# A change to a kernel

A Trainium2 kernel in raw Bass. Each change is traced through the code before it is run; then its result is given, and at the end why.

## The inputs

From the reference program:

~~~python
kernel_name = 'mk_rec_standalone_d1_rec_r8_c379e7'
_drawn_inputs = setup_inputs
def setup_inputs(seed: int=0):
    np.random.seed(seed)
    _w = jnp.asarray
    def _rec_inputs():
        import jax
        import jax.numpy as jnp
        _rk = jax.random.key(seed)
        r_x = -0.000292821 + 1.00034 * jax.random.normal(jax.random.fold_in(_rk, 1), (512, 64, 32), jnp.float32)
        return r_x
    r_x = _rec_inputs()
    def _L0_rec_setup():
        import jax, jax.numpy as jnp
        import numpy as np
        B, F, E = (256, 64, 32)
        H1, H2 = (64, 64)
        def _cin_layer(x0, hidden, W, b, n_fields, h_prev):
            Wr = W.reshape(W.shape[0], n_fields, h_prev)
            z = jnp.einsum('ofh,bef,beh->boe', Wr, x0, hidden) + b[:, None]
            return jax.nn.relu(z)
        key = jax.random.key(seed)
        k_x, k_w1, k_b1, k_w2, k_b2 = jax.random.split(key, 5)
        x = jax.random.normal(k_x, (B, F, E), dtype=jnp.float32)
        lim1 = float(np.sqrt(6.0 / (F * F + 2 * H1)))
        W1 = jax.random.uniform(k_w1, (2 * H1, F * F), jnp.float32, -lim1, lim1)
        b1 = jnp.zeros((2 * H1,), jnp.float32)
        lim2 = float(np.sqrt(6.0 / (F * H1 + H2)))
        W2 = jax.random.uniform(k_w2, (H2, F * H1), jnp.float32, -lim2, lim2)
        b2 = jnp.zeros((H2,), jnp.float32)
        return {'x': x, 'W1': W1, 'b1': b1, 'W2': W2, 'b2': b2}
    _L0_rec_all = _L0_rec_setup()
    _L0_rec_in = {k: v for k, v in _L0_rec_all.items() if k in ('W1', 'b1', 'W2', 'b2')}
    del _L0_rec_all
    return {'r_x': r_x, 'L0_rec_W1': _L0_rec_in['W1'], 'L0_rec_b1': _L0_rec_in['b1'], 'L0_rec_W2': _L0_rec_in['W2'], 'L0_rec_b2': _L0_rec_in['b2']}
def setup_inputs(seed=0):
    import zlib
    import numpy as np
    out = dict(_drawn_inputs(seed))
    spreads = {'L0_rec_b1': (0.0, 0.1), 'L0_rec_b2': (0.0, 0.1)}
    factors = {}
    for name, (base, spread) in spreads.items():
        noise = np.random.default_rng([zlib.crc32(name.encode()), seed]).standard_normal(out[name].shape)
        drawn = base * np.exp(spread * noise) if base else spread * noise
        out[name] = jnp.asarray(drawn.astype(out[name].dtype))
    for name, factor in factors.items():
        out[name] = (out[name] * factor).astype(out[name].dtype)
    return out
~~~

## The kernel

This version passes the check below.

~~~python
import concourse.bass as bass
from concourse import mybir
from contextlib import ExitStack
F = 64
O1, O2 = 128, 64
E = 32
W = 512
BT = W // E
NT = 8
NC1, NC2 = 2, 4
K1 = NC1 * NT
SLOTS = 3
NS = 6
PAIR = 2
X_RING, H_RING, L_RING = 3, 6, 6
G = 4
KW = NS * PAIR
HG = NT // G
NB = (NC2 - 1) * HG
NP = HG
RING = 3
STEP = 1 + NB
PE_1 = [("h", 0), ("h", 1), ("l", 0), ("w", 0), ("l", 1), ("h", 2), ("l", 2), ("h", 3), ("l", 3), ("h", 4),
        ("h", 5), ("l", 4), ("l", 5), ("far", 0)]
PE_FIRST = [("h", 0), ("h", 1), ("l", 0), ("l", 1), ("h", 2), ("h", 3), ("l", 2), ("l", 3), ("h", 4), ("h", 5),
            ("l", 4), ("w", 0), ("l", 5), ("far", 0)]
PE_2 = [("b", 0), ("b", 1), ("p", 0), ("b", 2), ("b", 3), ("p", 1), ("b", 4), ("b", 5)]
DVE_ORDER = [("x", 3), ("w", 0), ("x", 4), ("b", 0), ("join", 0), ("x", 5), ("b", 1), ("b", 2), ("sums", 0),
             ("next x", 0), ("next far", 0), ("b", 3), ("next x", 1), ("b", 4), ("next x", 2), ("b", 5)]
ACT_ORDER = [("h", 3), ("h", 4), ("take z2", 0), ("h", 5), ("next v", 0), ("relu z2", 0), ("take z1", 0), ("next h", 0), ("next far", 0),
             ("load v", 0), ("turn", 1), ("next h", 1), ("turn", 2), ("next h", 2), ("turn", 3)]
X_FIRST = 3
W1_PARTS = [(0, 2), (2, 6), (6, KW), (KW, K1 + 1)]
R_PARTS = [(0, 2), (2, 4), (4, NT)]
def build(nc, turned, dup, w1, w1_swapped, w2, parity, b1, b2, out_direct, out_second):
    f32 = mybir.dt.float32
    f32r = mybir.dt.float32r
    ALU = mybir.AluOpType
    ACT = mybir.ActivationFunctionType
    AX = mybir.AxisListType
    tiles = turned.shape[0]
    LOOPS = (tiles - 2) // SLOTS
    assert 1 + SLOTS * LOOPS == tiles - 1
    assert SLOTS * STEP % RING == 0 and SLOTS * NS % X_RING == 0 and NS % H_RING == 0 and NS % L_RING == 0
    ctx = ExitStack()
    with ctx:
        def sb(name, shape, dtype=f32):
            return ctx.enter_context(nc.sbuf_tensor(name, shape, dtype))
        def pb(name, shape):
            return ctx.enter_context(nc.psum_tensor(name, shape, f32))
        def sem(name):
            return ctx.enter_context(nc.semaphore(name))
        R = sb("R", [128, SLOTS, NT, W])
        V = sb("V", [128, NC1, W])
        w1_hi = sb("w1_hi", [128, KW, O1], f32r)
        w1_lo = sb("w1_lo", [128, KW, O1], f32r)
        w1_whole = sb("w1_whole", [128, K1 + 1 - KW, O1])
        w1_far_hi = sb("w1_far_hi", [64, O1], f32r)
        w1_far_r = sb("w1_far_r", [64, O1])
        w1_far = sb("w1_far", [64, O1], f32r)
        w2_sb = sb("w2_sb", [128, NC2 * NT, O2])
        parity_sb = sb("parity_sb", [128, 2])
        b1_sb = sb("b1_sb", [O1, 1])
        b2_sb = sb("b2_sb", [2 * O2, 1])
        x1 = sb("x1", [128, X_RING, PAIR, W])
        x1_hi = sb("x1_hi", [128, H_RING, PAIR, W], f32r)
        x1_lo = sb("x1_lo", [128, L_RING, PAIR, W], f32r)
        z = sb("z", [128, RING, G, W])
        zp = sb("zp", [128, NP, G, W])
        far = sb("far", [64, W])
        far_hi = sb("far_hi", [64, W], f32r)
        far_lo = sb("far_lo", [64, W], f32r)
        hid = sb("hid", [128, W])
        Hd = sb("Hd", [128, SLOTS, W])
        low_half = sb("low_half", [128, W])
        joined = sb("joined", [128, W])
        rows = sb("rows", [128, W])
        sums = sb("sums", [128, tiles + 1, BT])
        Vp = pb("Vp", [128, NC1, W])
        Hp = pb("Hp", [128, NC2 - 1, W])
        acc1 = pb("acc1", [O1, W])
        acc2 = pb("acc2", [2 * O2, W])
        z_flat = z[:].rearrange("p r g w -> p (r g w)")
        w1_raw = z_flat[:, 0:(K1 + 1) * O1].rearrange("p (k o) -> p k o", o=O1)
        w1_other = z_flat[:, (K1 + 1) * O1:2 * (K1 + 1) * O1].rearrange("p (k o) -> p k o", o=O1)
        b1_loaded = sem("b1_loaded")
        w1_loaded = [sem(f"w1_loaded{i}") for i in range(len(W1_PARTS))]
        w2_loaded = sem("w2_loaded")
        w1_summed = sem("w1_summed")
        w1_rounded = sem("w1_rounded")
        w1_ready = sem("w1_ready")
        r_loaded = [sem(f"r_loaded{s}") for s in range(SLOTS)]
        first_loaded = [sem(f"first_loaded{i}") for i in range(len(R_PARTS) - 1)] + [r_loaded[0]]
        v_loaded = sem("v_loaded")
        v_ready = sem("v_ready")
        h_ready = sem("h_ready")
        hid_ready = sem("hid_ready")
        hd_loaded = sem("hd_loaded")
        direct_ready = sem("direct_ready")
        low_half_ready = sem("low_half_ready")
        joined_ready = sem("joined_ready")
        second_ready = sem("second_ready")
        rows_summed = sem("rows_summed")
        far_made = sem("far_made")
        far_hi_made = sem("far_hi_made")
        far_lo_made = sem("far_lo_made")
        w1_far_ready = sem("w1_far_ready")
        z_made = sem("z_made")
        z_used = sem("z_used")
        x_made = sem("x_made")
        hi_made = sem("hi_made")
        hi_used = sem("hi_used")
        lo_made = sem("lo_made")
        lo_used = sem("lo_used")
        zp_made = sem("zp_made")
        zp_used = sem("zp_used")
        z1_done = sem("z1_done")
        stored = sem("stored")
        block = ctx.enter_context(nc.Block())
        def times(n, k, count, more=0):
            return n * (SLOTS * count) + (k * count + more)
        def tile(n, k):
            return times(n, k, 1)
        def is_first(n, k):
            return isinstance(n, int) and (n, k) == (0, 0)
        def is_last(n, k):
            return isinstance(n, int) and tile(n, k) == tiles - 1
        def rounds(n, k):
            return n + k // SLOTS + 1
        def w_group(n, k):
            return 0 if is_first(n, k) else times(n, k, STEP, 1 - STEP)
        def b_group(n, k, b):
            return times(n, k, STEP, (1 if is_last(n, k) else 2) + b)
        def buffer(group, k, *more):
            return group(0, k, *more) % RING
        def exists(n, k):
            return not isinstance(n, int) or tile(n, k) < tiles
        def steps(engine, step, loops=LOOPS):
            step(0, 0)
            with engine.Fori(0, loops) as n:
                for k in range(1, 1 + SLOTS):
                    step(n, k)
            for n in range(loops, LOOPS):
                for k in range(1, 1 + SLOTS):
                    step(n, k)
        @block.sync
        def _(sp):
            def load(n, k):
                s = k % SLOTS
                sp.dma_start(R[:, s, :, :],
                             bass.AP(tensor=turned.tensor, offset=times(n, k, 156 * W),
                                     ap=[[W, 128], [4 * W, NT], [1, W]])).then_inc(r_loaded[s], 16)
            def reload(n, k):
                sp.wait_ge(z_used, b_group(n, k - SLOTS, NB))
                load(n, k)
            def load_w1(part):
                first, end = W1_PARTS[part]
                for raw, source in ((w1_raw, w1), (w1_other, w1_swapped)):
                    sp.dma_start(raw[:, first:end, :], source[:, first:end, :]).then_inc(w1_loaded[part], 16)
            def load_first(part):
                t, end = R_PARTS[part]
                sp.dma_start(R[:, 0, t:end, :],
                             bass.AP(tensor=turned.tensor, offset=4 * t * W,
                                     ap=[[W, 128], [4 * W, end - t], [1, W]])).then_inc(first_loaded[part], 16)
            sp.dma_start(parity_sb[:], parity).then_inc(w1_loaded[0], 16)
            load_w1(0)
            load_first(0)
            load_first(1)
            load_w1(1)
            load_first(2)
            load_w1(2)
            load_w1(3)
            sp.dma_start(b1_sb[:], b1).then_inc(b1_loaded, 16)
            sp.wait_ge(hi_made, 3)
            load(0, 1)
            sp.dma_start(w2_sb[:], w2).then_inc(w2_loaded, 16)
            sp.dma_start(b2_sb[:], b2).then_inc(w2_loaded, 16)
            load(0, 2)
            loads = (tiles - SLOTS) // SLOTS
            with sp.Fori(1, 1 + loads) as n:
                for k in range(SLOTS):
                    reload(n, k)
            for k in range((tiles - SLOTS) % SLOTS):
                reload(1 + loads, k)
            sp.wait_ge(rows_summed, tiles)
            sp.dma_start(out_direct, sums[0:64, 0:tiles, :]).then_inc(stored, 16)
            sp.wait_ge(rows_summed, tiles + 1)
            sp.dma_start(out_second, sums[64:128, 1:tiles + 1, :]).then_inc(stored, 16)
            sp.wait_ge(stored, 32)
        @block.scalar
        def _(act):
            def load_v(n, k):
                if not is_first(n, k):
                    act.wait_ge(v_ready, tile(n, k))
                    act.wait_ge(far_made, tile(n, k))
                act.dma_start(V[:], bass.AP(tensor=dup.tensor, offset=times(n, k, 160 * W),
                                            ap=[[W, 128], [32 * W, NC1], [1, W]])).then_inc(v_loaded, 16)
            def copy_v(n, k):
                act.wait_ge(v_loaded, times(n, k + 1, 16))
                if not is_first(n, k):
                    act.wait_ge(x_made, times(n, k, NS))
                    act.wait_ge(z_made, 1 if isinstance(n, int) and k == 1 else times(n, k - 1, STEP, 2 - STEP))
                nc.scalar.activation(Vp[:], V[:], ACT.Copy).then_inc(v_ready, 1)
            def turn_h(n, k, c):
                if c == 1:
                    act.wait_ge(hd_loaded, times(n, k + 1, 32))
                if not is_first(n, k):
                    act.wait_ge(z_made, b_group(n, k - 1, c * HG))
                size = 64 if c == 2 else 32
                for q in range(0, 128, size):
                    to = (q + 32 * c) % 128
                    last = nc.scalar.activation(Hp[to:to + size, c - 1, :], Hd[q:q + size, k % SLOTS, :], ACT.Copy)
                last.then_inc(h_ready, 1)
            def high_part(n, k, s):
                act.wait_ge(x_made, times(n, k, NS, s + 1))
                if not is_first(n, k):
                    act.wait_ge(hi_used, times(n, k, NS, s + 1 - H_RING))
                nc.scalar.activation(x1_hi[:, s % H_RING, :, :], x1[:, (k * NS + s) % X_RING, :, :],
                                     ACT.Copy).then_inc(hi_made, 1)
            def take_z1(n, k):
                act.wait_ge(z1_done, tile(n, k + 1))
                if not is_first(n, k):
                    act.wait_ge(hd_loaded, times(n, k, 32))
                nc.scalar.activation(hid[64:128, :], acc1[64:128, :], ACT.Relu,
                                     bias=b1_sb[64:128, :]).then_inc(hid_ready, 1)
                if not is_first(n, k):
                    act.wait_ge(rows_summed, tile(n, k))
                nc.scalar.activation(rows[0:64, :], acc1[0:64, :], ACT.Relu,
                                     bias=b1_sb[0:64, :]).then_inc(direct_ready, 1)
                act.wait_ge(hid_ready, tile(n, k + 1))
                for r in range(2):
                    act.dma_start(Hd[r::2, k % SLOTS, :], hid[64:128, :]).then_inc(hd_loaded, 16)
            def far_high_part(n, k):
                act.wait_ge(far_made, tile(n, k + 1))
                if not is_first(n, k):
                    act.wait_ge(z1_done, tile(n, k))
                nc.scalar.activation(far_hi[:], far[:], ACT.Copy).then_inc(far_hi_made, 1)
            def take_z2(n, k):
                act.wait_ge(z_used, b_group(n, k, NB))
                nc.scalar.activation(low_half[64:128, :], acc2[0:64, :], ACT.Copy).then_inc(low_half_ready, 1)
            def relu_z2(n, k):
                act.wait_ge(joined_ready, tile(n, k + 1))
                act.wait_ge(rows_summed, tile(n, k + 1))
                nc.scalar.activation(rows[64:128, :], joined[64:128, :], ACT.Relu,
                                     bias=b2_sb[64:128, :]).then_inc(second_ready, 1)
            def step(n, k):
                for what, number in ACT_ORDER:
                    if what == "h" and not is_first(n, k):
                        high_part(n, k + 1, number)
                    if what == "next h" and exists(n, k + 2):
                        high_part(n, k + 2, number)
                    if what == "next v" and exists(n, k + 2):
                        copy_v(n, k + 2)
                    if what == "take z1":
                        take_z1(n, k + 1)
                    if what == "load v" and exists(n, k + 3):
                        load_v(n, k + 3)
                    if what == "next far" and exists(n, k + 2):
                        far_high_part(n, k + 2)
                    if what == "take z2" and not is_first(n, k):
                        take_z2(n, k - 1)
                    if what == "relu z2" and not is_first(n, k):
                        relu_z2(n, k - 1)
                    if what == "turn":
                        turn_h(n, k + 1, number)
            def round_w1(part):
                act.wait_ge(w1_summed, part + 1)
                if part == len(W1_PARTS) - 1:
                    nc.scalar.activation(w1_far_hi[:], w1_whole[0:64, K1 - KW, :], ACT.Copy).then_inc(w1_rounded, 1)
                else:
                    some = slice(*W1_PARTS[part])
                    nc.scalar.activation(w1_hi[:, some, :], w1_raw[:, some, :], ACT.Copy).then_inc(w1_rounded, 1)
            load_v(0, 0)
            copy_v(0, 0)
            round_w1(0)
            high_part(0, 0, 0)
            high_part(0, 0, 1)
            load_v(0, 1)
            round_w1(1)
            high_part(0, 0, 2)
            high_part(0, 0, 3)
            round_w1(2)
            high_part(0, 0, 4)
            round_w1(3)
            high_part(0, 0, 5)
            far_high_part(0, 0)
            act.wait_ge(b1_loaded, 16)
            copy_v(0, 1)
            for s in range(X_FIRST):
                high_part(0, 1, s)
            take_z1(0, 0)
            high_part(0, 1, 3)
            far_high_part(0, 1)
            turn_h(0, 0, 1)
            load_v(0, 2)
            high_part(0, 1, 4)
            turn_h(0, 0, 2)
            high_part(0, 1, 5)
            turn_h(0, 0, 3)
            act.wait_ge(w2_loaded, 32)
            steps(act, step, LOOPS - 1)
            n, k = LOOPS, 1
            take_z2(n, k - 1)
            relu_z2(n, k - 1)
            take_z2(n, k)
            relu_z2(n, k)
        @block.vector
        def _(dve):
            def v_copy(c, count):
                return Vp[:, NC1 - 1 - c, :].unsqueeze(1).to_broadcast([128, count, W])
            def split_products(n, k, s):
                if s == 0:
                    dve.wait_ge(v_ready, tile(n, k + 1))
                if is_first(n, k) and s * PAIR in (0, 2, 4):
                    dve.wait_ge(first_loaded[s], 16)
                elif not is_first(n, k) and s == 0:
                    dve.wait_ge(r_loaded[k % SLOTS], 16 * rounds(n, k))
                if not is_first(n, k) or s >= X_RING:
                    dve.wait_ge(lo_made, times(n, k, NS, s + 1 - X_RING))
                c, t = divmod(s * PAIR, NT)
                nc.vector.tensor_tensor(x1[:, (k * NS + s) % X_RING, :, :], v_copy(c, PAIR),
                                        R[:, k % SLOTS, t:t + PAIR, :], ALU.mult).then_inc(x_made, 1)
            def whole_products(n, k):
                if not is_first(n, k):
                    free = w_group(n, k) - RING + 1
                    if not isinstance(n, int) or free > 0:
                        dve.wait_ge(z_used, free)
                c, t = divmod(KW, NT)
                nc.vector.tensor_tensor(z[:, buffer(w_group, k), :, :], v_copy(c, G),
                                        R[:, k % SLOTS, t:t + G, :], ALU.mult).then_inc(z_made, 1)
            def layer2_products(n, k, b):
                c, half = divmod(b, HG)
                if half == 0:
                    dve.wait_ge(h_ready, times(n, k, NC2 - 1, c + 1))
                if not is_first(n, k) or b_group(n, k, b) >= RING:
                    dve.wait_ge(z_used, b_group(n, k, b) - RING + 1)
                nc.vector.tensor_tensor(z[:, (b_group(0, k, b) - (1 if is_last(n, k) else 0)) % RING, :, :],
                                        Hp[:, c, :].unsqueeze(1).to_broadcast([128, G, W]),
                                        R[:, k % SLOTS, half * G:(half + 1) * G, :], ALU.mult).then_inc(z_made, 1)
            def far_products(n, k):
                if not is_first(n, k):
                    dve.wait_ge(far_lo_made, tile(n, k))
                nc.vector.tensor_tensor(far[:], Vp[0:64, NC1 - 1, :], V[64:128, NC1 - 1, :],
                                        ALU.mult).then_inc(far_made, 1)
            def join_z2(n, k):
                dve.wait_ge(low_half_ready, tile(n, k + 1))
                if not is_first(n, k):
                    dve.wait_ge(second_ready, tile(n, k))
                nc.vector.tensor_tensor(joined[64:128, :], acc2[64:128, :], low_half[64:128, :],
                                        ALU.add).then_inc(joined_ready, 1)
            def sum_rows(n, k, part):
                nc.vector.tensor_reduce(sums[part, bass.ds(tile(n, k), 1), :].rearrange("p o b -> p (o b)"),
                                        rows[part, :].rearrange("p (b e) -> p b e", e=E),
                                        AX.X, ALU.add).then_inc(rows_summed, 1)
            def step(n, k):
                for what, number in DVE_ORDER:
                    if what == "x" and not is_last(n, k):
                        split_products(n, k + 1, number)
                    if what == "next x" and exists(n, k + 2):
                        split_products(n, k + 2, number)
                    if what == "w" and not is_last(n, k):
                        whole_products(n, k + 1)
                    if what == "b":
                        layer2_products(n, k, number)
                    if what == "next far" and exists(n, k + 2):
                        far_products(n, k + 2)
                    if what == "join" and not is_first(n, k):
                        join_z2(n, k - 1)
                    if what == "sums":
                        dve.wait_ge(direct_ready, tile(n, k + 1))
                        if not is_first(n, k):
                            dve.wait_ge(second_ready, tile(n, k))
                        sum_rows(n, k, slice(0, 64 if is_first(n, k) else 128))
            def sum_w1(part):
                first, end = W1_PARTS[part]
                dve.wait_ge(w1_loaded[part], 48 if part == 0 else 32)
                if part == 0:
                    nc.vector.scalar_tensor_tensor(out=w1_raw[:, 0, :], in0=w1_other[:, 0, :],
                                                   scalar=parity_sb[:, 0:1], in1=w1_raw[:, 0, :],
                                                   op0=ALU.mult, op1=ALU.add)
                    first = 1
                to = w1_whole[:] if part == len(W1_PARTS) - 1 else w1_raw[:, first:end, :]
                nc.vector.tensor_tensor(to, w1_raw[:, first:end, :], w1_other[:, first:end, :],
                                        ALU.add).then_inc(w1_summed, 1)
            def low_w1(part):
                dve.wait_ge(w1_rounded, part + 1)
                dve.wait_ge(w1_summed, part + 1)
                some = slice(*W1_PARTS[part])
                nc.vector.tensor_tensor(w1_lo[:, some, :], w1_raw[:, some, :], w1_hi[:, some, :].bitcast(f32),
                                        ALU.subtract).then_inc(w1_ready, 1)
            sum_w1(0)
            split_products(0, 0, 0)
            low_w1(0)
            split_products(0, 0, 1)
            far_products(0, 0)
            sum_w1(1)
            low_w1(1)
            split_products(0, 0, 2)
            split_products(0, 0, 3)
            sum_w1(2)
            low_w1(2)
            split_products(0, 0, 4)
            sum_w1(3)
            dve.wait_ge(w1_summed, 4)
            dve.wait_ge(w1_ready, 3)
            split_products(0, 0, 5)
            whole_products(0, 0)
            nc.vector.tensor_scalar(w1_far_r[:], w1_whole[0:64, K1 - KW, :], parity_sb[0:64, 0:1], None,
                                    ALU.mult).then_inc(w1_far_ready, 1)
            dve.wait_ge(w1_rounded, len(W1_PARTS))
            dve.wait_ge(w1_far_ready, 1)
            nc.vector.scalar_tensor_tensor(out=w1_far[:], in0=w1_far_hi[:].bitcast(f32), scalar=parity_sb[0:64, 1:2],
                                           in1=w1_far_r[:], op0=ALU.mult, op1=ALU.add).then_inc(w1_far_ready, 1)
            for s in range(X_FIRST):
                split_products(0, 1, s)
            far_products(0, 1)
            steps(dve, step, LOOPS - 1)
            step(LOOPS, 1)
            join_z2(LOOPS, 1)
            dve.wait_ge(second_ready, tiles)
            sum_rows(LOOPS, 2, slice(64, 128))
        @block.gpsimd
        def _(pool):
            def far_low_part(n, k):
                pool.wait_ge(far_hi_made, tile(n, k + 1))
                nc.gpsimd.tensor_tensor(far_lo[:], far[:], far_hi[:].bitcast(f32), ALU.subtract).then_inc(far_lo_made, 1)
            def low_part(n, k, s):
                pool.wait_ge(hi_made, times(n, k, NS, s + 1))
                if not is_first(n, k):
                    pool.wait_ge(lo_used, times(n, k, NS, s + 1 - L_RING))
                nc.gpsimd.tensor_tensor(x1_lo[:, s % L_RING, :, :], x1[:, (k * NS + s) % X_RING, :, :],
                                        x1_hi[:, s % H_RING, :, :].bitcast(f32), ALU.subtract).then_inc(lo_made, 1)
            def layer2(n, k):
                s = k % SLOTS
                pool.wait_ge(r_loaded[s], 16 * rounds(n, k))
                pool.wait_ge(hd_loaded, times(n, k + 1, 32))
                for g in range(NP):
                    if not is_first(n, k):
                        pool.wait_ge(zp_used, times(n, k - 1, NP, g + 1))
                    nc.gpsimd.tensor_tensor(
                        zp[:, g, :, :], Hd[:, s, :].unsqueeze(1).to_broadcast([128, G, W]),
                        R[:, s, g * G:(g + 1) * G, :], ALU.mult).then_inc(zp_made, 1)
            def layer1(n, k):
                for s in range(NS):
                    low_part(n, k, s)
                far_low_part(n, k)
            def step(n, k):
                layer1(n, k + 1)
                layer2(n, k)
            layer1(0, 0)
            steps(pool, step)
            layer2(LOOPS, 1)
        @block.tensor
        def _(pe):
            def layer1(n, k):
                if not is_first(n, k):
                    pe.wait_ge(direct_ready, tile(n, k))
                order = PE_FIRST if is_first(n, k) else PE_1
                for at, (what, number) in enumerate(order):
                    first, final = at == 0, at == len(order) - 1
                    if what == "h":
                        if is_first(n, k):
                            pe.wait_ge(w1_ready, [number * PAIR < end for _, end in W1_PARTS].index(True) + 1)
                        pe.wait_ge(hi_made, times(n, k, NS, number + 1))
                        for g in range(PAIR):
                            for w1_part in (w1_hi, w1_lo):
                                last = nc.tensor.matmul(acc1[:], w1_part[:, number * PAIR + g, :],
                                                        x1_hi[:, number % H_RING, g, :],
                                                        start=first and g == 0 and w1_part is w1_hi, stop=False)
                        last.then_inc(hi_used, 1)
                    if what == "l":
                        pe.wait_ge(lo_made, times(n, k, NS, number + 1))
                        for g in range(PAIR):
                            last = nc.tensor.matmul(acc1[:], w1_hi[:, number * PAIR + g, :],
                                                    x1_lo[:, number % L_RING, g, :],
                                                    start=False, stop=final and g == PAIR - 1)
                        last.then_inc(lo_used, 1)
                    if what == "w":
                        if is_first(n, k):
                            pe.wait_ge(w1_summed, len(W1_PARTS))
                        pe.wait_ge(z_made, 1 if is_first(n, k) else times(n, k, STEP, 2 - STEP))
                        for g in range(G):
                            last = nc.tensor.matmul(acc1[:], w1_whole[:, g, :], z[:, buffer(w_group, k), g, :],
                                                    start=False, stop=False)
                        last.then_inc(z_used, 1)
                    if what == "far":
                        pe.wait_ge(far_lo_made, tile(n, k + 1))
                        if is_first(n, k):
                            pe.wait_ge(w1_far_ready, 2)
                        nc.tensor.matmul(acc1[:], w1_far[:], far_hi[:], start=False, stop=False)
                        nc.tensor.matmul(acc1[:], w1_far[:], far_lo[:], start=False, stop=final).then_inc(z1_done, 1)
            def contract2(kt, g, products, first, final):
                half = g % 2
                return nc.tensor.matmul(acc2[half * O2:(half + 1) * O2, :], w2_sb[:, kt + g, :], products[:, g, :],
                                        start=first and g < 2, stop=final and g >= G - 2)
            def layer2(n, k):
                if not is_first(n, k):
                    pe.wait_ge(joined_ready, tile(n, k))
                for at, (what, number) in enumerate(PE_2):
                    first, final = at == 0, at == len(PE_2) - 1
                    if what == "b":
                        pe.wait_ge(z_made, b_group(n, k, number + 1))
                        for g in range(G):
                            last = contract2(NT + number * G, g,
                                             z[:, (b_group(0, k, number) - (1 if is_last(n, k) else 0)) % RING, :, :],
                                             first, final)
                        last.then_inc(z_used, 1)
                    if what == "p":
                        pe.wait_ge(zp_made, times(n, k, NP, number + 1))
                        for g in range(G):
                            last = contract2(number * G, g, zp[:, number, :, :], False, False)
                        last.then_inc(zp_used, 1)
            def step(n, k):
                layer1(n, k + 1)
                layer2(n, k)
            layer1(0, 0)
            pe.wait_ge(w2_loaded, 32)
            steps(pe, step)
            layer2(LOOPS, 1)
def kernel(r_x, L0_rec_W1, L0_rec_b1, L0_rec_W2, L0_rec_b2):
    import numpy as np
    import concourse.bacc as bacc
    from concourse import mybir
    from concourse.bass_utils import run_bass_kernel_spmd as run
    x = np.asarray(r_x)
    tiles = x.shape[0] // BT
    xt = x.reshape(tiles, BT, F, E).transpose(0, 2, 1, 3).reshape(tiles, F, W)
    row = np.arange(128 + 4 * (NT - 1))
    turned = np.ascontiguousarray(xt[:, (row // 2 + row % 2) % F, :])
    dup = np.ascontiguousarray(xt[:, ((np.arange(160) - 32) // 2) % F, :])
    i, r = np.arange(128) // 2, np.arange(128) % 2
    t = np.arange(NT)
    f = (i[:, None] + 2 * t[None, :] + r[:, None]) % F
    h = (i[:, None] - 16 * np.arange(NC2)[None, :]) % F
    ff = np.broadcast_to(f[:, None, :], (128, NC2, NT)).reshape(128, NC2 * NT)
    hh = np.broadcast_to(h[:, :, None], (128, NC2, NT)).reshape(128, NC2 * NT)
    w2 = np.asarray(L0_rec_W2).reshape(O2, F, F)
    w2 = np.ascontiguousarray(w2[:, ff, hh].transpose(1, 2, 0))
    near = i % 32
    f1 = np.concatenate([ff[:, :NC1 * NT], near[:, None]], axis=1)
    h1 = np.concatenate([hh[:, :NC1 * NT], near[:, None] + 32], axis=1)
    w1 = np.asarray(L0_rec_W1).reshape(O1, F, F)
    w1a = np.ascontiguousarray(w1[:, f1, h1].transpose(1, 2, 0))
    w1b = np.ascontiguousarray(w1[:, h1, f1].transpose(1, 2, 0))
    arrays = {
        "turned": turned, "dup": dup, "w1": w1a, "w1_swapped": w1b, "w2": w2,
        "parity": np.stack([r, 1 - 2 * r], axis=1).astype(np.float32),
        "b1": np.asarray(L0_rec_b1).reshape(O1, 1).copy(),
        "b2": np.tile(np.asarray(L0_rec_b2).reshape(O2, 1), (2, 1)),
    }
    nc = bacc.Bacc("TRN2", target_bir_lowering=False, num_devices=1)
    f32 = mybir.dt.float32
    args = [nc.dram_tensor(name, a.shape, f32, kind="ExternalInput").ap() for name, a in arrays.items()]
    out_direct = nc.dram_tensor("out_direct", (O2, tiles, BT), f32, kind="ExternalOutput").ap()
    out_second = nc.dram_tensor("out_second", (O2, tiles, BT), f32, kind="ExternalOutput").ap()
    build(nc, *args, out_direct, out_second)
    result = run(nc, [arrays], core_ids=[0]).results[0]
    direct = result["out_direct"].reshape(O2, tiles * BT)
    second = result["out_second"].reshape(O2, tiles * BT)
    return np.ascontiguousarray(np.concatenate([direct, second], axis=0).T)
~~~

## The check

Each version is built for the chip and then run in the instruction-level simulator with its race detector on. The run must end, and the outputs must be finite and agree with the reference within bounds. A version can fail by a data race, a semaphore race, a deadlock, NaN or inf, wrong values, a read of memory that it has not written, or a refusal by the build. The simulator fills memory that was never written with NaN and refuses most reads of bytes that still belong to an earlier tile.

## Change 1, to the kernel above

~~~diff
--- before.py
+++ after.py
@@ -10,24 +10,27 @@
 NC1, NC2 = 2, 4
 K1 = NC1 * NT
 SLOTS = 3
-NS = 6
+NS = 7
 PAIR = 2
-X_RING, H_RING, L_RING = 3, 6, 6
+X_RING = 3
+PART_BUFFER = [0, 1, 2, 3, 4, 5, 2]
+KW = NS * PAIR
+GW = K1 - KW
 G = 4
-KW = NS * PAIR
 HG = NT // G
 NB = (NC2 - 1) * HG
 NP = HG
 RING = 3
 STEP = 1 + NB
 PE_1 = [("h", 0), ("h", 1), ("l", 0), ("w", 0), ("l", 1), ("h", 2), ("l", 2), ("h", 3), ("l", 3), ("h", 4),
-        ("h", 5), ("l", 4), ("l", 5), ("far", 0)]
+        ("l", 4), ("h", 5), ("l", 5), ("h", 6), ("l", 6), ("far", 0)]
 PE_FIRST = [("h", 0), ("h", 1), ("l", 0), ("l", 1), ("h", 2), ("h", 3), ("l", 2), ("l", 3), ("h", 4), ("h", 5),
-            ("l", 4), ("w", 0), ("l", 5), ("far", 0)]
+            ("l", 4), ("w", 0), ("l", 5), ("h", 6), ("l", 6), ("far", 0)]
 PE_2 = [("b", 0), ("b", 1), ("p", 0), ("b", 2), ("b", 3), ("p", 1), ("b", 4), ("b", 5)]
-DVE_ORDER = [("x", 3), ("w", 0), ("x", 4), ("b", 0), ("join", 0), ("x", 5), ("b", 1), ("b", 2), ("sums", 0),
-             ("next x", 0), ("next far", 0), ("b", 3), ("next x", 1), ("b", 4), ("next x", 2), ("b", 5)]
-ACT_ORDER = [("h", 3), ("h", 4), ("take z2", 0), ("h", 5), ("next v", 0), ("relu z2", 0), ("take z1", 0), ("next h", 0), ("next far", 0),
+DVE_ORDER = [("x", 3), ("w", 0), ("x", 4), ("b", 0), ("join", 0), ("x", 5), ("b", 1), ("x", 6), ("b", 2),
+             ("sums", 0), ("next x", 0), ("next far", 0), ("b", 3), ("next x", 1), ("next far low", 0),
+             ("b", 4), ("next x", 2), ("b", 5)]
+ACT_ORDER = [("h", 3), ("h", 4), ("take z2", 0), ("h", 5), ("h", 6), ("next v", 0), ("relu z2", 0), ("take z1", 0), ("next h", 0), ("next far", 0),
              ("load v", 0), ("turn", 1), ("next h", 1), ("turn", 2), ("next h", 2), ("turn", 3)]
 X_FIRST = 3
 W1_PARTS = [(0, 2), (2, 6), (6, KW), (KW, K1 + 1)]
@@ -41,7 +44,7 @@
     tiles = turned.shape[0]
     LOOPS = (tiles - 2) // SLOTS
     assert 1 + SLOTS * LOOPS == tiles - 1
-    assert SLOTS * STEP % RING == 0 and SLOTS * NS % X_RING == 0 and NS % H_RING == 0 and NS % L_RING == 0
+    assert SLOTS * STEP % RING == 0 and SLOTS * NS % X_RING == 0
     ctx = ExitStack()
     with ctx:
         def sb(name, shape, dtype=f32):
@@ -63,11 +66,10 @@
         b1_sb = sb("b1_sb", [O1, 1])
         b2_sb = sb("b2_sb", [2 * O2, 1])
         x1 = sb("x1", [128, X_RING, PAIR, W])
-        x1_hi = sb("x1_hi", [128, H_RING, PAIR, W], f32r)
-        x1_lo = sb("x1_lo", [128, L_RING, PAIR, W], f32r)
+        x1_hi = sb("x1_hi", [128, max(PART_BUFFER) + 1, PAIR, W], f32r)
+        x1_lo = sb("x1_lo", [128, max(PART_BUFFER) + 1, PAIR, W], f32r)
         z = sb("z", [128, RING, G, W])
         zp = sb("zp", [128, NP, G, W])
-        far = sb("far", [64, W])
         far_hi = sb("far_hi", [64, W], f32r)
         far_lo = sb("far_lo", [64, W], f32r)
         hid = sb("hid", [128, W])
@@ -78,6 +80,7 @@
         sums = sb("sums", [128, tiles + 1, BT])
         Vp = pb("Vp", [128, NC1, W])
         Hp = pb("Hp", [128, NC2 - 1, W])
+        far = pb("far", [64, W])
         acc1 = pb("acc1", [O1, W])
         acc2 = pb("acc2", [2 * O2, W])
         z_flat = z[:].rearrange("p r g w -> p (r g w)")
@@ -133,6 +136,9 @@
             return times(n, k, STEP, (1 if is_last(n, k) else 2) + b)
         def buffer(group, k, *more):
             return group(0, k, *more) % RING
+        def freed(n, k, s):
+            before = [i for i in range(s - NS, s) if PART_BUFFER[i % NS] == PART_BUFFER[s]][-1]
+            return 0 if is_first(n, k) and before < 0 else times(n, k, NS, before + 1)
         def exists(n, k):
             return not isinstance(n, int) or tile(n, k) < tiles
         def steps(engine, step, loops=LOOPS):
@@ -213,9 +219,10 @@
                 last.then_inc(h_ready, 1)
             def high_part(n, k, s):
                 act.wait_ge(x_made, times(n, k, NS, s + 1))
-                if not is_first(n, k):
-                    act.wait_ge(hi_used, times(n, k, NS, s + 1 - H_RING))
-                nc.scalar.activation(x1_hi[:, s % H_RING, :, :], x1[:, (k * NS + s) % X_RING, :, :],
+                free = freed(n, k, s)
+                if not isinstance(free, int) or free > 0:
+                    act.wait_ge(hi_used, free)
+                nc.scalar.activation(x1_hi[:, PART_BUFFER[s], :, :], x1[:, (k * NS + s) % X_RING, :, :],
                                      ACT.Copy).then_inc(hi_made, 1)
             def take_z1(n, k):
                 act.wait_ge(z1_done, tile(n, k + 1))
@@ -283,6 +290,7 @@
             high_part(0, 0, 4)
             round_w1(3)
             high_part(0, 0, 5)
+            high_part(0, 0, 6)
             far_high_part(0, 0)
             act.wait_ge(b1_loaded, 16)
             copy_v(0, 1)
@@ -296,6 +304,7 @@
             high_part(0, 1, 4)
             turn_h(0, 0, 2)
             high_part(0, 1, 5)
+            high_part(0, 1, 6)
             turn_h(0, 0, 3)
             act.wait_ge(w2_loaded, 32)
             steps(act, step, LOOPS - 1)
@@ -326,8 +335,8 @@
                     if not isinstance(n, int) or free > 0:
                         dve.wait_ge(z_used, free)
                 c, t = divmod(KW, NT)
-                nc.vector.tensor_tensor(z[:, buffer(w_group, k), :, :], v_copy(c, G),
-                                        R[:, k % SLOTS, t:t + G, :], ALU.mult).then_inc(z_made, 1)
+                nc.vector.tensor_tensor(z[:, buffer(w_group, k), 0:GW, :], v_copy(c, GW),
+                                        R[:, k % SLOTS, t:t + GW, :], ALU.mult).then_inc(z_made, 1)
             def layer2_products(n, k, b):
                 c, half = divmod(b, HG)
                 if half == 0:
@@ -342,6 +351,9 @@
                     dve.wait_ge(far_lo_made, tile(n, k))
                 nc.vector.tensor_tensor(far[:], Vp[0:64, NC1 - 1, :], V[64:128, NC1 - 1, :],
                                         ALU.mult).then_inc(far_made, 1)
+            def far_low_part(n, k):
+                dve.wait_ge(far_hi_made, tile(n, k + 1))
+                nc.vector.tensor_tensor(far_lo[:], far[:], far_hi[:].bitcast(f32), ALU.subtract).then_inc(far_lo_made, 1)
             def join_z2(n, k):
                 dve.wait_ge(low_half_ready, tile(n, k + 1))
                 if not is_first(n, k):
@@ -355,7 +367,8 @@
             def step(n, k):
                 for what, number in DVE_ORDER:
                     if what == "x" and not is_last(n, k):
-                        split_products(n, k + 1, number)
+                        if not (is_first(n, k) and number == X_FIRST):
+                            split_products(n, k + 1, number)
                     if what == "next x" and exists(n, k + 2):
                         split_products(n, k + 2, number)
                     if what == "w" and not is_last(n, k):
@@ -364,6 +377,8 @@
                         layer2_products(n, k, number)
                     if what == "next far" and exists(n, k + 2):
                         far_products(n, k + 2)
+                    if what == "next far low" and exists(n, k + 2):
+                        far_low_part(n, k + 2)
                     if what == "join" and not is_first(n, k):
                         join_z2(n, k - 1)
                     if what == "sums":
@@ -404,6 +419,7 @@
             dve.wait_ge(w1_summed, 4)
             dve.wait_ge(w1_ready, 3)
             split_products(0, 0, 5)
+            split_products(0, 0, 6)
             whole_products(0, 0)
             nc.vector.tensor_scalar(w1_far_r[:], w1_whole[0:64, K1 - KW, :], parity_sb[0:64, 0:1], None,
                                     ALU.mult).then_inc(w1_far_ready, 1)
@@ -411,9 +427,13 @@
             dve.wait_ge(w1_far_ready, 1)
             nc.vector.scalar_tensor_tensor(out=w1_far[:], in0=w1_far_hi[:].bitcast(f32), scalar=parity_sb[0:64, 1:2],
                                            in1=w1_far_r[:], op0=ALU.mult, op1=ALU.add).then_inc(w1_far_ready, 1)
-            for s in range(X_FIRST):
+            split_products(0, 1, 0)
+            far_low_part(0, 0)
+            for s in range(1, X_FIRST):
                 split_products(0, 1, s)
             far_products(0, 1)
+            split_products(0, 1, X_FIRST)
+            far_low_part(0, 1)
             steps(dve, step, LOOPS - 1)
             step(LOOPS, 1)
             join_z2(LOOPS, 1)
@@ -421,15 +441,13 @@
             sum_rows(LOOPS, 2, slice(64, 128))
         @block.gpsimd
         def _(pool):
-            def far_low_part(n, k):
-                pool.wait_ge(far_hi_made, tile(n, k + 1))
-                nc.gpsimd.tensor_tensor(far_lo[:], far[:], far_hi[:].bitcast(f32), ALU.subtract).then_inc(far_lo_made, 1)
             def low_part(n, k, s):
                 pool.wait_ge(hi_made, times(n, k, NS, s + 1))
-                if not is_first(n, k):
-                    pool.wait_ge(lo_used, times(n, k, NS, s + 1 - L_RING))
-                nc.gpsimd.tensor_tensor(x1_lo[:, s % L_RING, :, :], x1[:, (k * NS + s) % X_RING, :, :],
-                                        x1_hi[:, s % H_RING, :, :].bitcast(f32), ALU.subtract).then_inc(lo_made, 1)
+                free = freed(n, k, s)
+                if not isinstance(free, int) or free > 0:
+                    pool.wait_ge(lo_used, free)
+                nc.gpsimd.tensor_tensor(x1_lo[:, PART_BUFFER[s], :, :], x1[:, (k * NS + s) % X_RING, :, :],
+                                        x1_hi[:, PART_BUFFER[s], :, :].bitcast(f32), ALU.subtract).then_inc(lo_made, 1)
             def layer2(n, k):
                 s = k % SLOTS
                 pool.wait_ge(r_loaded[s], 16 * rounds(n, k))
@@ -443,7 +461,6 @@
             def layer1(n, k):
                 for s in range(NS):
                     low_part(n, k, s)
-                far_low_part(n, k)
             def step(n, k):
                 layer1(n, k + 1)
                 layer2(n, k)
@@ -465,21 +482,21 @@
                         for g in range(PAIR):
                             for w1_part in (w1_hi, w1_lo):
                                 last = nc.tensor.matmul(acc1[:], w1_part[:, number * PAIR + g, :],
-                                                        x1_hi[:, number % H_RING, g, :],
+                                                        x1_hi[:, PART_BUFFER[number], g, :],
                                                         start=first and g == 0 and w1_part is w1_hi, stop=False)
                         last.then_inc(hi_used, 1)
                     if what == "l":
                         pe.wait_ge(lo_made, times(n, k, NS, number + 1))
                         for g in range(PAIR):
                             last = nc.tensor.matmul(acc1[:], w1_hi[:, number * PAIR + g, :],
-                                                    x1_lo[:, number % L_RING, g, :],
+                                                    x1_lo[:, PART_BUFFER[number], g, :],
                                                     start=False, stop=final and g == PAIR - 1)
                         last.then_inc(lo_used, 1)
                     if what == "w":
                         if is_first(n, k):
                             pe.wait_ge(w1_summed, len(W1_PARTS))
                         pe.wait_ge(z_made, 1 if is_first(n, k) else times(n, k, STEP, 2 - STEP))
-                        for g in range(G):
+                        for g in range(GW):
                             last = nc.tensor.matmul(acc1[:], w1_whole[:, g, :], z[:, buffer(w_group, k), g, :],
                                                     start=False, stop=False)
                         last.then_inc(z_used, 1)
~~~

### Trace

1. The diff in order, facts only.
   - Constants: `NS` 6→7, `KW` 12→14, `GW` = 16−14 = 2. `PART_BUFFER = [0,1,2,3,4,5,2]` replaces `H_RING` and `L_RING`.
   - PE orders: h6 and l6 added.
   - DVE order: x6 and "next far low" added. ACT order: h6 added.
   - Tensors: `x1_hi` and `x1_lo` keep 6 buffers. `far` moves from SBUF to PSUM.
   - Waits: `freed()` supplies the `hi_used` and `lo_used` waits.
   - `whole_products` and the PE "w" loop use `GW`.
   - `far_low_part` moves from Pool to DVE.
   - Prologue: slice 6 added on ACT and DVE; x3 of tile 1 and two far-low calls moved ahead of the loop.

2. Space. `w1_hi` and `w1_lo` grow 1024 B each per partition, `w1_whole` goes from 5 to 3 columns (−1024 B), and `far` leaves (−2048 B). The SBUF net is −1024 B. PSUM holds `Vp` 2 + `Hp` 3 + `far` 1 + `acc1` 1 + `acc2` 1 = 8 banks of 2 KiB, exactly full. `far` starts at 5 × 2 KiB, so it does not straddle a bank.

3. Operand rules for `far` in PSUM. `far_products` reads `Vp` (PSUM) and `V` (SBUF) and writes fp32, a 4-byte dtype. `far_low_part` reads `far` (PSUM) and `far_hi` (SBUF). The Trainium skill's PSUM page allows a VectorE instruction one PSUM tensor input, and each has one. ScalarE may read PSUM. GpSimd may not, and it no longer touches `far`.

4. Coverage of the contraction. Slices s=0..6 cover columns 0..13; s=6 gives `divmod(12, 8)` = (1,4), so R rows 4:6. Whole gives `divmod(14, 8)` = (1,6), R rows 6:8. `W1_PARTS` is (0,2),(2,6),(6,14),(14,17); `w1_whole` has 3 columns and the far column is index `K1 - KW` = 2. PE "w" reads g=0,1, both written. For h6, `12 < 14` selects part 2, so `w1_ready` ≥ 3, which `low_w1(2)` reaches.

5. x1 ring. 21 % 3 = 0, so the static index `(k * NS + s) % 3` holds across loop trips. Slice s of tile t waits `lo_made` ≥ 7t+s−2, the count at which the low part of the slice three earlier is done; that low part waited on its `hi_made`. Both readers of the slot are covered, also across tiles: tile 1 slice 0 waits for 5, low 4 of tile 0.

6. Buffer 2 is used twice per tile. Does high 6 overwrite what h2 or low 2 still reads?
   - `freed(n,k,6)`: candidates −1 and 2, the last is 2, giving 7t+3. In both PE orders the h items ascend, so `hi_used` 7t+3 means h2 is done. `lo_used` 7t+3 means l2 is done.
   - Pool's low 2 also reads `x1_hi[2]`. High 6 waits `x_made` 7t+7, and that product waited `lo_made` ≥ 7t+4, past low 2.
   - Slice 2 of the next tile: before = −1, so the wait is 7t, all the previous tile's uses. Its product waited `lo_made` ≥ 7t, so low 6 is done.
   - Slices 0, 1, 3, 4 and 5 have before = s−7, giving 7t+s−6, the old buffer's own use. First tile: 0 for s<6, 3 for s=6.

7. Can that early reuse stall PE? High 6 needs only h2, low 6 only l2. PE_1 places h6 after l5, and PE_FIRST places it after w0 and l5. On the first tile w0 needs `whole_products(0,0)`, behind x6 on DVE; x6 needs `lo_made` 4, which needs no PE step. Nothing circles.

8. The `far` chain. `far_products(t)` waits `far_lo_made` ≥ t, so low t−1 has finished, and low t−1 waited `far_hi_made` ≥ t, so ACT's read of the bank is over. ACT waits `far_made` t+1 before reading. `far_low_part(t)` waits `far_hi_made` t+1. DVE and ACT accesses to this bank are therefore always ordered. `far_hi` and `far_lo` are read by PE: `far_high_part(t)` waits `z1_done` ≥ t, and far low follows it, so both writes come after the previous tile's matmuls.

9. Prologue liveness, now that DVE blocks on ACT.
   - x0 of tile 1 needs `v_ready` 2. `copy_v(0,1)` needs `x_made` 7 and `z_made` 1, both earlier on DVE.
   - `far_low_part(0,0)` needs far-high 0, which follows high 6; high 6 needs h2 on PE, available.
   - `far_low_part(0,1)` needs far-high 1, behind `take_z1(0,0)` and `high_part(0,1,3)`. The latter needs `x_made` 11, which the moved `split_products(0, 1, X_FIRST)` supplies before DVE blocks. That product needs `lo_made` 8, the low part of tile 1 slice 0, whose high part is earlier on ACT.
   - `take_z1(0,0)` needs `z1_done` 1: PE far needs `far_lo_made` 1 and `w1_far_ready` 2, both issued earlier.
   - High 2 of tile 1 waits `hi_used` 7, h6 of tile 0, reachable.

10. First step, t=0. x3 is skipped, matching the hoist, so `x_made` is not counted twice. w0 has free = −1 and no wait. x4 `lo_made` 9; b0 `h_ready` 1 from turn 1, ahead of high 4 on ACT; x5; b1 `z_used` 1; x6 `lo_made` 11; b2 `z_used` 2 from w of tile 1, and turn 2 follows high 4, already fed. "next x" 0 needs `v_ready` 3; `copy_v(0,2)` needs `x_made` 14 and `z_made` 2, both made.

11. Middle step t. Could "next far low" deadlock? It needs far-high t+2, behind `take_z1` t+1 and next h0. Next h0's product is earlier on DVE. `take_z1` needs `rows_summed` t+1, the earlier "sums" item, and `z1_done` t+2. PE's layer 1 of t+1 needs x up to 6, w, and far low t+1, all issued before; it does not need b3 to b5 of tile t. ACT's turns, which need b1 and later, stand behind next far. b3 waits `z_used` 7t+3, b0 used by PE after layer 1 of t+1, and h6 and l6 there are supplied.

12. Last trips. 32 tiles, `LOOPS` 10. "next far", "next far low" and ACT's next far share `exists(n, k + 2)`, so far values cover 0..31; at tile 30 all three stop. x6 for tile 31 comes in step t=30, and so does ACT's h6.

13. z overlays the raw weights. `whole_products(0,0)` writes floats 0..1023; ACT's reads of `w1_raw` ended before `w1_rounded` 3, awaited in `low_w1(2)`, and sums are awaited through `w1_summed` 4. `copy_v` still waits for all slices of the previous tile, now 7 each, plus its whole group.

14. Weighing. Numerically two columns move from the fp32 product to the three-term split already used for the others. The riskiest new access is high 6 writing `x1_hi[2]` after low 2; it is closed by `dve.wait_ge(lo_made, times(n, k, NS, s + 1 - X_RING))` behind `x_made`. The riskiest new wait, far low on DVE, resolves as in steps 9 and 11. No fault was found, so the forecast is a pass.

Verdict before the run: it passes the check (chance of passing: 88 in 100).

### Result

The version passed the check.

## Why change 1 passed

A near version failed with a data race:

~~~text
RaceCondition: Single-core race (core 0)
WRITE(x1_hi) without proper synchronization with prior op READ(x1_hi) which is Pool instruction #12, but this WRITE is only synchronized with Pool instructions through #11.
Prior Instruction I-1192 :  PL TensorTensor wait:S[lo_used]>=1 out=[dt.float32r@x1_lo_set:[[6144, 128], [1, 1024]]] in=[dt.float32@x1_set:[[3072, 128], [1, 1024]], dt.float32@x1_hi_set:[[6144, 128], [1, 1024]]] op=AluOpType.subtract  update:S[lo_made]++1
[cut]
~~~

From that version to this one (the hunks that bear on the fault; 3 others are left out):

~~~diff
--- before.py
+++ after.py
@@ -13,5 +13,6 @@
 NS = 7
 PAIR = 2
-X_RING, H_RING, L_RING = 3, 6, 6
+X_RING = 3
+PART_BUFFER = [0, 1, 2, 3, 4, 5, 2]
 KW = NS * PAIR
 GW = K1 - KW
@@ -136,7 +137,7 @@
         def buffer(group, k, *more):
             return group(0, k, *more) % RING
-        def freed(n, k, s, ring):
-            before = s - ring if s >= ring else s + (NS - 1 - s) // ring * ring - NS
-            return times(n, k, NS, before + 1)
+        def freed(n, k, s):
+            before = [i for i in range(s - NS, s) if PART_BUFFER[i % NS] == PART_BUFFER[s]][-1]
+            return 0 if is_first(n, k) and before < 0 else times(n, k, NS, before + 1)
         def exists(n, k):
             return not isinstance(n, int) or tile(n, k) < tiles
@@ -219,7 +220,8 @@
             def high_part(n, k, s):
                 act.wait_ge(x_made, times(n, k, NS, s + 1))
-                if not is_first(n, k) or s >= H_RING:
-                    act.wait_ge(hi_used, freed(n, k, s, H_RING))
-                nc.scalar.activation(x1_hi[:, s % H_RING, :, :], x1[:, (k * NS + s) % X_RING, :, :],
+                free = freed(n, k, s)
+                if not isinstance(free, int) or free > 0:
+                    act.wait_ge(hi_used, free)
+                nc.scalar.activation(x1_hi[:, PART_BUFFER[s], :, :], x1[:, (k * NS + s) % X_RING, :, :],
                                      ACT.Copy).then_inc(hi_made, 1)
             def take_z1(n, k):
@@ -442,8 +444,9 @@
             def low_part(n, k, s):
                 pool.wait_ge(hi_made, times(n, k, NS, s + 1))
-                if not is_first(n, k) or s >= L_RING:
-                    pool.wait_ge(lo_used, freed(n, k, s, L_RING))
-                nc.gpsimd.tensor_tensor(x1_lo[:, s % L_RING, :, :], x1[:, (k * NS + s) % X_RING, :, :],
-                                        x1_hi[:, s % H_RING, :, :].bitcast(f32), ALU.subtract).then_inc(lo_made, 1)
+                free = freed(n, k, s)
+                if not isinstance(free, int) or free > 0:
+                    pool.wait_ge(lo_used, free)
+                nc.gpsimd.tensor_tensor(x1_lo[:, PART_BUFFER[s], :, :], x1[:, (k * NS + s) % X_RING, :, :],
+                                        x1_hi[:, PART_BUFFER[s], :, :].bitcast(f32), ALU.subtract).then_inc(lo_made, 1)
             def layer2(n, k):
                 s = k % SLOTS
~~~

The easiest place to break was Pool's read of `x1_hi` when slice 6 shares a buffer. `high_part` waits on `x_made` and `hi_used`, never directly on `lo_made`. Pool's read is therefore ordered only indirectly, chiefly through the product's `dve.wait_ge(lo_made, times(n, k, NS, s + 1 - X_RING))`, which covers low parts at least three slices back.

With `PART_BUFFER = [0, 1, 2, 3, 4, 5, 2]`, buffer 2 goes from slice 2 to slice 6 (four apart) and on to the next tile's slice 2 (three apart). That last product waits for `lo_made` 7t, so low 6 is done.

The near version used `s % H_RING` with 6, so slice 6 and the next tile's slice 0 shared buffer 0, one slice apart. The product of tile 1 slice 0 waits for `lo_made` 5. `hi_used` 7 adds low 5, because l5 precedes h6 in `PE_FIRST`. Low 6 stays unordered.

The message names a Pool read of `x1_hi` with `wait:S[lo_used]>=1`, the value near `freed` gives for slice 6 of tile 0. The write is likely `high_part(0, 1, 0)`; its line is cut. The deciding rule, that a write must be ordered after every earlier reader, comes from the message; the distance of three comes from the code.

On a chip. No chip run of this version is shown, and a pass in the simulator leaves that open.

The trace in hindsight. The forecast was right. Step 6 decided it: it followed Pool's read of `x1_hi[2]` as well as PE's, and took the ordering from the product's `lo_made` wait, 7t+4 for high 6 and 7t for the next tile's slice 2. Recounted, both hold. Step 6 checked Pool's read only for buffer 2; the other buffers are reused seven slices apart, beyond the three that wait needs. The pass settles, for the simulator, the liveness arguments of steps 7, 9, 10 and 11 and the full eight banks of step 2.

To carry over. When ring slots are remapped so that two slices of a tile share a buffer, list every reader of it, including one whose completion the writer does not wait for directly, and check that the reuse distance, across the tile boundary too, is at least what the indirect wait covers.
